# A change to a kernel

A Trainium2 kernel in raw Bass. Each change is traced through the code before it is run; then its result is given, and at the end why.

## The inputs

From the reference program:

~~~python
kernel_name = 'mk_dlrm_tower_d1_rec_r8_b3a1e7'
~~~

The reference program's inputs, by name, type and shape:

~~~text
dense_ctx: float32 [512, 16]
ids: int32 [512, 26]
tbl_0: float32 [12500, 32]
tbl_1: float32 [1250, 32]
tbl_2: float32 [1250, 32]
tbl_3: float32 [1000, 32]
tbl_4: float32 [12500, 32]
tbl_5: float32 [1000, 32]
tbl_6: float32 [1250, 32]
tbl_7: float32 [1250, 32]
tbl_8: float32 [1000, 32]
tbl_9: float32 [12500, 32]
tbl_10: float32 [1000, 32]
tbl_11: float32 [12500, 32]
tbl_12: float32 [125000, 32]
tbl_13: float32 [1000, 32]
tbl_14: float32 [12500, 32]
tbl_15: float32 [125000, 32]
tbl_16: float32 [12500, 32]
tbl_17: float32 [1000, 32]
tbl_18: float32 [1000, 32]
tbl_19: float32 [125000, 32]
tbl_20: float32 [125000, 32]
tbl_21: float32 [12500, 32]
tbl_22: float32 [1000, 32]
tbl_23: float32 [125000, 32]
tbl_24: float32 [125000, 32]
tbl_25: float32 [12500, 32]
W_top1: float32 [272, 512]
b_top1: float32 [512]
W_top2: float32 [512, 256]
b_top2: float32 [256]
W_top3: float32 [256, 1]
L0_rec_W1: float32 [128, 26, 26]
L0_rec_b1: float32 [128]
L0_rec_W2: float32 [128, 128, 26]
L0_rec_b2: float32 [128]
~~~

## The kernel

This version passes the check below. Parts that the changes do not touch are left out, as marked.

~~~python
from contextlib import ExitStack
import concourse.bass as bass
from concourse import mybir
from concourse.alu_op_type import AluOpType as ALU
F32 = mybir.dt.float32
BF16 = mybir.dt.bfloat16
I32 = mybir.dt.int32
ACT = mybir.ActivationFunctionType
AX = mybir.AxisListType
P = 128
NF = 26
NH = NF // 2
K = 32
B = 512
G = B // P
NT = P // 4
PARTS = ((0, NH), (NH, NF - 2), (NF - 2, NF))
Q1 = (NH + 1) // 2
Q2 = NH - Q1
NIN = NH + Q1 * (Q1 - 1) // 2 + Q2 * (Q2 - 1) // 2
SGL = NIN
ONE = SGL + NH
HALF = 64
ACR = HALF
NX = Q1 * Q2
MC = ACR + NX
assert ONE + 2 == HALF
BLK = 4
NB = NT // BLK
L3_AT = 1
OH_AT = (NB + 1, NB + 3)
WARM_CTX, WARM_VA = 9, 7
RING = 3
MIX = NX + NH * NH
PR = NIN + NX + NIN + 1
PR_ACROSS, PR_OWN, PR_ONE = NIN, NIN + NX, PR - 1
GR = NH * NF + NH * NH
GCH = (127, 128, 126, 126)
GC = len(GCH)
GOFF = tuple(sum(GCH[:i]) for i in range(GC))
assert sum(GCH) == GR and GOFF[2] <= NH * NF and GCH[2] == GCH[3]
H = 128
CTX = 16
SLOTS = P // CTX
CTX_SLOTS = ("hi", "mid", "lo", None, "hi", "mid", "hi", None)
D1, D2 = 512, 256
OH = (3, 5, 8, 10)
OH_G = 1
OCT = 8
OR = 1000 // OCT
M1, M2 = D1 // P, D2 // P
def inner_pairs():
    at, out = NH, []
    for q_first, q_end in ((0, Q1), (Q1, NH)):
        for p in range(q_first, q_end - 1):
            n = q_end - 1 - p
            out.append((at, p, p + 1, n))
            at += n
    assert at == NIN
    return out
def build(nc, a, y):
    with ExitStack() as ctx:
        def sb(name, shape, dt=F32):
            return ctx.enter_context(nc.sbuf_tensor(name, shape, dt))
        def sem(name):
            return ctx.enter_context(nc.semaphore(name))
        idx = sb("idx", [P, G, NF], I32)
        emb = sb("emb", [P, G, NF * K])
        L = [sb(f"l_{x}", [P, NT, MC]) for x in "ab"]
        R = sb("r", [P, NT, 4, NF])
        t_a = sb("t_a", [P, NF, P])
        t_b = sb("t_b", [P, NH, P])
        gram = sb("gram", [P, GC, P])
        ident = sb("ident", [P, P])
        w1 = sb("w1", [P, NF, NF])
        w2_room = sb("w2_room", [P, NF * PR])
        prod = w2_room[:, :].rearrange("p (j w) -> p j w", w=PR)
# ... lines 78 to 82 left out
        w1_of = [w1s[:, 0:PR + MIX], w1s[:, PR + NX:]]
        w1g = sb("w1g", [P, GR])
        mix = sb("mix", [P, NF, MIX])
        vh = [sb(f"vh_{x}", [P, NH, MC]) for x in "ab"]
        vh_own = sb("vh_own", [P, NH, P])
        v_a = sb("v_a", [P, NF, H])
        v_b = sb("v_b", [P, NH, H])
        wg = sb("wg", [P, GC, H])
        rows = sb("rows", [10, P])
        cols = sb("cols", [P, 10])
# ... lines 93 to 98 left out
        wt1 = sb("wt1", [P, 2, D1])
        wt1c_in = sb("wt1c_in", [P, D1])
        wt1c_mid = sb("wt1c_mid", [P, D1], BF16)
        wt1c_rest = [sb(f"wt1c_rest{i}", [P, D1]) for i in range(2)]
        wt1c = sb("wt1c", [P, D1], BF16)
        wt2 = sb("wt2", [P, M1, D2])
        z = sb("z", [P, 2, P])
# ... lines 106 to 119 left out
        gram_dram = nc.dram_tensor("gram_scratch", [GR, P], F32, kind="Internal").ap()
        ring = [ctx.enter_context(nc.psum_tensor(f"ring{i}", [P, 512], F32)) for i in range(RING)]
        sg = [ctx.enter_context(nc.psum_tensor(f"sg_{x}", [P, 512], F32)) for x in "ab"]
        sgt = [bank[:, 0:NT * NH].rearrange("p (t f) -> p t f", f=NH) for bank in sg]
        zp = [None, ctx.enter_context(nc.psum_tensor("z2p", [P, 512], F32))[:, 0:P]]
        h1p = ctx.enter_context(nc.psum_tensor("h1p", [P, M1, P], F32))
        h2y = ctx.enter_context(nc.psum_tensor("h2y", [P, 4, P], F32))
# ... lines 127 to 141 left out
        pre_out = sem("pre_out")
        w1_ready = sem("w1_ready")
        vh_mixed = sem("vh_mixed")
        vh_ready = sem("vh_ready")
        zeroed = sem("zeroed")
        singles = sem("singles")
        singles_out = sem("singles_out")
        r_ready = sem("r_ready")
        pairs = sem("pairs")
        t_done = sem("t_done")
        t_out = sem("t_out")
        gram_a_stored = sem("gram_a_stored")
        gram_b_stored = sem("gram_b_stored")
        gram_in = sem("gram_in")
        z2_done = sem("z2_done")
# ... lines 157 to 175 left out
        kb_ready = sem("kb_ready")
        def cut(count, most):
            return [(j, min(most, count - j)) for j in range(0, count, most)]
        pre = [("ctx", 0, 0), ("small", 0, 0)]
        pre += [("mix", x, 1) for x in range(NF)]
        pre += [("wg", 0, 0)]
        pre += [("va", j, n) for j, n in cut(NH, 4)]
        EARLY = len(pre)
        pre += [("vb", j, n) for j, n in cut(NH, 4)]
        LATE = len(pre)
        pre += [("own", j, n) for j, n in cut(NH, 4)]
        at = {b: n for n, b in enumerate(pre)}
        turns = [("pre", n) for n in range(EARLY)] + [("t", n) for n in range(2 * NB)]
        def picks(g):
            return [("oh", (g - OH_G) * 2 + k) for k in range(2)] if OH_G <= g < G else []
        turns += [("pre", n) for n in range(EARLY, LATE)] + picks(1)
        turns += [("pre", n) for n in range(LATE, len(pre))] + [("z1", 0)]
        for g in range(1, G):
            for n in range(2 * NB):
                turns += [("t", 2 * NB * g + n)]
                if n in OH_AT and picks(g + 1):
                    turns += [picks(g + 1)[OH_AT.index(n)]]
            turns += [("z1", g)]
        turn_of = {t: i for i, t in enumerate(turns)}
        def bank_of(kind, n):
            return ring[turn_of[kind, n] % RING]
        def bank_free(kind, n):
            i = turn_of[kind, n] - RING
            if i < 0:
                return None
            old, m = turns[i]
            return {"pre": pre_out, "t": t_out, "z1": z1_ready, "oh": picked_out}[old], m + 1
        h1_tail = [bank[:, 0:P] for bank in ring if bank is not bank_of("z1", G - 1)] + [bank[:, 0:P] for bank in sg]
        MIX_OUT = [at[("mix", NH - 1, 1)] + 1, at[("mix", NF - 1, 1)] + 1]
        def rows_of(g, f0, f1):
            return sum(not (g >= OH_G and f in OH) for f in range(f0, f1))
        block = ctx.enter_context(nc.Block())
        @block.sync
        def _(sp):
            sp.dma_start(idx[:, :, :], a["ids"].rearrange("(g p) f -> p g f", p=P)).then_inc(ids_in, 16)
            sp.dma_start(w2t[:, :, :], a["L0_rec_W2"]).then_inc(w2_in, 16)
            sp.dma_start(w1[:, :, :], a["L0_rec_W1"]).then_inc(w1_in, 16)
            sp.dma_start(wt1[:, :, :], a["W_top1"][0:2 * P, :].rearrange("(c p) n -> p c n", p=P)).then_inc(wt_in, 16)
            for s in range(SLOTS):
                sp.dma_start(wt1c_in[s * CTX:(s + 1) * CTX, :], a["W_top1"][2 * P:2 * P + CTX, :]).then_inc(wt1c_loaded, 16)
            sp.dma_start(wt2[:, :, :], a["W_top2"].rearrange("(c p) n -> p c n", p=P)).then_inc(wt_in, 16)
            sp.dma_start(octet[0:OR, :, :], a["octet_ids"]).then_inc(octet_in, 16)
            sp.dma_start(place_in[:, :, :], a["place_ids"]).then_inc(place_loaded, 16)
            for i, f in enumerate(OH):
                sp.dma_start(small_tbl[0:OR, i, :], a[f"tbl_{f}"].rearrange("(r a) d -> r (a d)", a=OCT)).then_inc(small_in, 16)
            for g in range(G):
                for c, (f0, f1) in enumerate(PARTS):
                    sp.wait_ge(gathered[g][c], 16 * rows_of(g, f0, f1))
                    sp.sem_inc(part_in, 1)
            sp.wait_ge(y_ready, G)
            sp.dma_start(y.rearrange("b o -> o b"), yrow[:, :]).then_inc(y_out, 16)
            sp.wait_ge(y_out, 16)
        @block.gpsimd
        def _(pool):
            pool.memset(ident[:, :], 0.0).then_inc(ident_step, 1)
            pool.wait_ge(ident_step, 1)
            pool.affine_select(out=ident[:, :], in_=ident[:, :], compare_op=ALU.not_equal, fill=1.0, base=0,
                               pattern=[[-1, P]], channel_multiplier=1).then_inc(ident_step, 1)
            pool.iota(iota_p[:, :], pattern=[[0, 1]], base=0, channel_multiplier=1).then_inc(iota_ready, 1)
            pool.iota(iota_a[:, :], pattern=[[1, OCT]], base=0, channel_multiplier=0).then_inc(iota_ready, 1)
            pool.wait_ge(ids_in, 16)
            for g in range(G):
                for f in range(NF):
                    if g >= OH_G and f in OH:
                        continue
                    part = [c for c, (f0, f1) in enumerate(PARTS) if f0 <= f < f1][0]
                    pool.indirect_dma_start(
                        out=emb[:, g, f * K:(f + 1) * K], out_offset=None, in_=a[f"tbl_{f}"][:, :],
                        in_offset=bass.IndirectOffsetOnAxis(ap=idx[:, g, f:f + 1], axis=0),
                    ).then_inc(gathered[g][part], 16)
        @block.vector
        def _(dve):
            dve.memset(ctx_x[:, :, :, :], 0.0).then_inc(ctx_split, 1)
            for c in range(2):
                dve.memset(L[c][:, :, ONE:ONE + 1], 1.0)
                dve.memset(L[c][:, :, ONE + 1:ACR], 0.0)
                dve.memset(vh[c][:, :, SGL:ACR], 0.0)
            dve.memset(vh_own[:, :, 0:HALF], 0.0)
            dve.wait_ge(ctx_loaded, 16)
            x = ctx_in
            for n, part in enumerate(("hi", "mid", "lo")):
# ... lines 262 to 268 left out
                    x = ctx_rest[n]
                last.then_inc(ctx_split, 1)
                dve.wait_ge(ctx_split, 2 * n + 3)
            dve.memset(vh_own[:, :, HALF:P], 0.0)
            dve.memset(R[:, 0:NT // 2, :, :], 0.0)
            dve.wait_ge(w1_in, 16)
            dve.tensor_tensor(w1ab, w1[:, 0:NH, NH:NF], w1[:, NH:NF, 0:NH].rearrange("p v u -> p u v"), ALU.add)
# ... lines 276 to 300 left out
            def mixed(c, x0, x1, quarters):
                first, n = (0, NH * NH) if not quarters else (NH * NH, NX)
                if c == 0:
                    first = NX - first if not quarters else 0
                v = mix[:, c * NH + x0:c * NH + x1, first:first + n]
                return v.rearrange("p x (u v) -> p x u v", v=NH if not quarters else Q2)
            def mixed_terms(c):
                dve.wait_ge(pre_out, MIX_OUT[c])
                def m(x, xn, u, un):
                    v = mixed(c, x, x + xn, False)
                    return v[:, :, u:u + un, :] if c == 0 else v[:, :, :, u:u + un].rearrange("p x j u -> p x u j")
                def sums(dst, x, xn, u, un):
                    return dve.tensor_tensor(dst, m(x, xn, u, un), m(u, un, x, xn).rearrange("p q x j -> p x q j"), ALU.add)
                out = vh[c]
                for p in range(NH):
                    dve.tensor_copy(out[:, :, p], m(p, 1, p, 1).rearrange("p a b j -> p (a b j)"))
                for col, p, q, n in inner_pairs():
                    sums(out[:, :, col:col + n].rearrange("p j (x q) -> p x q j", x=1), p, 1, q, n)
                for p in range(Q1):
                    col = ACR + p * Q2
                    last = sums(out[:, :, col:col + Q2].rearrange("p j (x q) -> p x q j", x=1), p, 1, Q1, Q2)
                last.then_inc(vh_mixed, 1)
            def add_unmixed(c):
                dve.wait_ge(pre_out, MIX_OUT[1])
                dve.wait_ge(vh_mixed, c + 1)
                v, w = vh[c], prod[:, (1 - c) * NH:(2 - c) * NH, :]
                if c == 0:
                    dve.tensor_copy(v[:, :, ONE], w[:, :, PR_ONE])
                dve.tensor_tensor(v[:, :, 0:NIN], v[:, :, 0:NIN], w[:, :, 0:NIN], ALU.add)
                dve.tensor_tensor(v[:, :, ACR:MC], v[:, :, ACR:MC], w[:, :, PR_ACROSS:PR_OWN], ALU.add).then_inc(vh_ready, 1)
            def own_terms(c):
                r = c * HALF
                for quarter, (x0, x1) in enumerate(((0, Q1), (Q1, NH))):
                    js = slice(Q1, NH) if quarter == 0 else slice(0, Q1)
                    def m(x, xn, u, un):
                        v = mixed(c, x, x + xn, True)
                        u -= x0
                        return v[:, :, u:u + un, :] if quarter == 0 else v[:, :, :, u:u + un].rearrange("p x j u -> p x u j")
                    for p in range(x0, x1):
                        dve.tensor_copy(vh_own[:, js, r + p], m(p, 1, p, 1).rearrange("p a b j -> p (a b j)"))
                    for col, p, q, n in inner_pairs():
                        if x0 <= p < x1:
                            last = dve.tensor_tensor(
                                vh_own[:, js, r + col:r + col + n].rearrange("p j (x q) -> p x q j", x=1),
                                m(p, 1, q, n), m(q, n, p, 1).rearrange("p q x j -> p x q j"), ALU.add)
                last.then_inc(vh_mixed, 1)
                dve.wait_ge(vh_mixed, 3 + c)
                v, w = vh_own[:, :, r:r + HALF], prod[:, c * NH:(c + 1) * NH, :]
                if c == 0:
                    dve.tensor_copy(v[:, :, ONE], w[:, :, PR_ONE])
                dve.tensor_tensor(v[:, :, 0:NIN], v[:, :, 0:NIN], w[:, :, PR_OWN:PR_ONE], ALU.add).then_inc(vh_ready, 1)
            def one_hot():
                dve.wait_ge(iota_ready, 2)
                dve.wait_ge(octet_in, 16)
# ... lines 355 to 368 left out
            def pick(g):
                for kind, n in picks(g):
# ... lines 371 to 379 left out
                    dst = emb[:, g, :].rearrange("p (f d) -> p f d", d=K)[:, f0:f1 + 1:f1 - f0, :]
                    dve.tensor_reduce(dst, masked.rearrange("p f a d -> p f d a"), AX.X, ALU.add).then_inc(picked_out, 1)
            def take_part(g, part):
                f0, f1 = PARTS[part]
                c = f0 // NH
                o = f0 - c * NH
                w = f1 - f0
                dve.wait_ge(part_in, 3 * g + part + 1)
                if part == 0 and picks(g):
                    dve.wait_ge(picked_out, picks(g)[-1][1] + 1)
                dve.transpose(sgt[c][:, :, o:o + w].rearrange("p t f -> p f t"),
                              emb[:, g, f0 * K:f1 * K]).then_inc(singles, 1)
                if g > 0 and part < 2:
                    dve.wait_ge(t_done, 2 * NB * (g - 1) + NB * (c + 1))
                dve.wait_ge(singles, 3 * g + part + 1)
                dve.tensor_copy(L[c][:, :, SGL + o:SGL + o + w], sgt[c][:, :, o:o + w]).then_inc(singles_out, 1)
                if g > 0 and part == 0:
                    dve.wait_ge(t_done, 2 * NB * g)
                for q in range(4):
                    s = slice(K * q, K * (q + 1))
                    last = dve.tensor_copy(R[s, :, q, f0:f1], sgt[c][s, :, o:o + w])
                last.then_inc(r_ready, 1)
            def squares(c):
                return dve.tensor_tensor(L[c][:, :, 0:NH], sgt[c], L[c][:, :, SGL:SGL + NH], ALU.mult)
            def products(c, runs):
                for col, p, q, n in runs:
                    last = dve.tensor_tensor(L[c][:, :, col:col + n], sgt[c][:, :, q:q + n],
                                             L[c][:, :, SGL + p:SGL + p + 1].to_broadcast([P, NT, n]), ALU.mult)
                return last
            inner = inner_pairs()
            across = [(ACR + p * Q2, p, Q1, Q2) for p in range(Q1)]
            def build_a(g):
                take_part(g, 0)
                dve.wait_ge(singles_out, 3 * g + 1)
                squares(0)
                products(0, inner + across).then_inc(pairs, 1)
            def build_b(g):
                take_part(g, 1)
                take_part(g, 2)
                dve.wait_ge(singles_out, 3 * g + 3)
                squares(1)
                products(1, inner + across).then_inc(pairs, 1)
            def split_wt1c():
                mid, lo = slice(P // 2, 3 * P // 4), slice(3 * P // 4, P)
                low = slice(P // 2, P)
                dve.wait_ge(wt1c_loaded, 16 * SLOTS)
                dve.tensor_copy(wt1c[:, :], wt1c_in[:, :]).then_inc(wt1c_split, 1)
                dve.wait_ge(wt1c_split, 1)
                dve.tensor_tensor(wt1c_rest[0][low, :], wt1c_in[low, :], wt1c[low, :], ALU.subtract).then_inc(wt1c_split, 1)
                dve.wait_ge(wt1c_split, 2)
                dve.tensor_copy(wt1c[mid, :], wt1c_rest[0][mid, :])
                dve.tensor_copy(wt1c_mid[lo, :], wt1c_rest[0][lo, :]).then_inc(wt1c_split, 1)
                dve.wait_ge(wt1c_split, 3)
                dve.tensor_tensor(wt1c_rest[1][lo, :], wt1c_rest[0][lo, :], wt1c_mid[lo, :], ALU.subtract).then_inc(wt1c_split, 1)
                dve.wait_ge(wt1c_split, 4)
                dve.tensor_copy(wt1c[lo, :], wt1c_rest[1][lo, :]).then_inc(wt1c_split, 1)
# ... lines 436 to 453 left out
        def _(pe):
            def keep_warm(count):
                for _ in range(count):
                    pe.matmul(h1p[:, 0, :], ident[:, :], ident[:, :], start=True, stop=True)
            def prepare(n):
                kind, c, m = pre[n]
                ps = bank_of("pre", n)
                if bank_free("pre", n):
                    pe.wait_ge(*bank_free("pre", n))
                if kind == "small":
                    pe.wait_ge(rows_in, 16 * 5)
                    last = pe.transpose(ps[:, 0:10], rows[:, :], ident[0:10, 0:10])
                elif kind == "ctx":
                    keep_warm(WARM_CTX)
                    pe.wait_ge(ctx_split, 7)
                    for g in range(G):
                        last = pe.transpose(ps[:, g * P:(g + 1) * P], ctx_x[:, g, :, :].rearrange("p s c -> p (s c)"), ident[:, :])
                elif kind == "mix":
                    if c == 0:
                        pe.wait_ge(w1_ready, 3)
                        pe.wait_ge(pre_out, at[("small", 0, 0)] + 1)
                        pe.wait_ge(w2_in, 16)
                    last = pe.matmul(ps[:, 0:PR + MIX], w2t[:, c, :], w1_of[c // NH], start=True, stop=True)
                elif kind == "wg":
                    pe.wait_ge(w1_ready, 4)
                    for i in range(GC):
                        w = GCH[i]
                        last = pe.transpose(ps[0:w, i * H:(i + 1) * H], w1g[:, GOFF[i]:GOFF[i] + w], ident[:, :])
                else:
                    if c == 0:
                        if kind == "va":
                            keep_warm(WARM_VA)
                        pe.wait_ge(vh_ready, {"va": 1, "vb": 2, "own": 4}[kind])
                    v = {"va": vh[0], "vb": vh[1], "own": vh_own}[kind]
                    for i in range(m):
                        last = pe.transpose(ps[0:v.shape[2], i * H:(i + 1) * H], v[:, c + i, :], ident[:, :])
                last.then_inc(pre_done, 1)
            def t_block(g, n, first):
                c, blk = divmod(n, NB)
                if blk == 0:
                    pe.wait_ge(pairs, 2 * g + c + 1)
                    if c == 0:
                        pe.wait_ge(r_ready, 3 * (g + 1))
                pe.wait_ge(*bank_free("t", 2 * NB * g + n))
                ps = bank_of("t", 2 * NB * g + n)
                for i in range(BLK):
                    t = blk * BLK + i
                    last = pe.matmul(ps[0:MC, i * 4 * NF:(i + 1) * 4 * NF], L[c][:, t, :],
                                     R[:, t, :, :].rearrange("p q f -> p (q f)"), start=True, stop=True)
                last.then_inc(t_done, 1)
            def look_up(g, ks=(0, 1)):
                for kind, n in [p for p in picks(g) if p[1] % 2 in ks]:
                    if n == 0:
                        pe.wait_ge(onehot_ready, 1)
                        pe.wait_ge(small_in, 16 * len(OH))
                    pe.wait_ge(*bank_free("oh", n))
                    ps = bank_of("oh", n)
                    for i in range(2):
                        f = 2 * (n % 2) + i
                        last = pe.matmul(ps[:, i * OCT * K:(i + 1) * OCT * K], onehot[0:OR, f, (g - OH_G) * P:(g - OH_G + 1) * P],
                                         small_tbl[0:OR, f, :], start=True, stop=True)
                    last.then_inc(picked, 1)
            def gram_part(g):
                pe.wait_ge(gram_in, 48 * (g + 1))
                pe.wait_ge(*bank_free("z1", g))
                for i in range(GC):
                    w = GCH[i]
                    last = pe.matmul(bank_of("z1", g)[:, 0:P], wg[0:w, i, :], gram[0:w, i, :], start=(i == 0), stop=(i == GC - 1))
                last.then_inc(z1_done, 1)
            def z_group(g, first, tail=False):
                pe.wait_ge(t_out, 2 * NB * g + NB)
                for j in range(NH, NF):
                    pe.matmul(zp[1], v_a[0:MC, j, :], t_a[0:MC, j, :], start=(j == NH), stop=False)
                pe.wait_ge(t_out, 2 * NB * (g + 1))
                if first:
                    pe.wait_ge(pre_out, LATE)
                for j in range(NH):
                    pe.matmul(zp[1], v_b[0:MC, j, :], t_b[0:MC, j, :], start=False, stop=False)
                def own():
                    for j in range(NH):
                        last = pe.matmul(zp[1], v_a[:, j, :], t_a[:, j, :], start=False, stop=(j == NH - 1))
                    last.then_inc(z2_done, 1)
                if first:
                    for n in range(LATE, len(pre)):
                        prepare(n)
                    pe.wait_ge(pre_out, len(pre))
                    gram_part(g)
                    own()
                    return
                if not tail:
                    own()
                    gram_part(g)
                    return
                own()
                gram_part(g)
                pe.wait_ge(z2_ready, g + 1)
                for m in range(M1):
                    pe.matmul(h1_tail[m], wt1c[:, m * P:(m + 1) * P], ctx_t[:, g, :], start=True, stop=False)
                    pe.matmul(h1_tail[m], wt1[:, 1, m * P:(m + 1) * P], z[:, 1, :], start=False, stop=False)
                pe.wait_ge(z1_ready, g + 1)
                for m in range(M1):
                    pe.matmul(h1_tail[m], wt1[:, 0, m * P:(m + 1) * P], z[:, 0, :],
                              start=False, stop=True).then_inc(h1_done, 1)
            def layer1(g):
                pe.wait_ge(z1_ready, g + 1)
                pe.wait_ge(z2_ready, g + 1)
                for m in range(M1):
                    s = slice(m * P, (m + 1) * P)
                    pe.matmul(h1p[:, m, :], wt1c[:, s], ctx_t[:, g, :], start=True, stop=False)
                    pe.matmul(h1p[:, m, :], wt1[:, 0, s], z[:, 0, :], start=False, stop=False)
                    last = pe.matmul(h1p[:, m, :], wt1[:, 1, s], z[:, 1, :], start=False, stop=True)
                last.then_inc(h1_done, 1)
            def layer2(g, out, tail=False):
                for m in range(M2):
                    for kc in range(M1):
                        if m == 0:
                            pe.wait_ge(h1_ready, M1 * g + kc + 1)
                        last = pe.matmul(out[m], wt2[:, kc, m * P:(m + 1) * P], h1[:, kc, :],
                                         start=(kc == 0), stop=(kc == M1 - 1))
                    if tail or m == M2 - 1:
                        last.then_inc(h2_done, 1)
            def layer3(g, out, tail=False):
                if not tail:
                    pe.wait_ge(h2_ready, M2 * (g + 1))
                for kc in range(M2):
                    if tail:
                        pe.wait_ge(h2_ready, M2 * g + kc + 1)
                    last = pe.matmul(out, cols[:, 6 + kc:7 + kc], h2[:, kc, :], start=(kc == 0), stop=(kc == M2 - 1))
                last.then_inc(y_done, 1)
            pe.wait_ge(ident_step, 2)
            for n in range(EARLY):
                prepare(n)
            for n in range(2 * NB):
                t_block(0, n, True)
            for n in range(EARLY, LATE):
                prepare(n)
# ... lines 590 to 593 left out
            for g in range(1, G - 1):
                layer1(g - 1)
                layer2(g - 1, h2p)
                for n in range(2 * NB):
                    t_block(g, n, False)
                    if n == L3_AT:
                        layer3(g - 1, yp)
                    if n in OH_AT:
                        look_up(g + 1, (OH_AT.index(n),))
                z_group(g, False)
            layer1(G - 2)
            layer2(G - 2, h2p)
            for n in range(2 * NB):
                t_block(G - 1, n, False)
                if n == L3_AT:
                    layer3(G - 2, yp)
# ... lines 610 to 614 left out
        def _(act):
# ... lines 616 to 621 left out
            def take_out(n):
# ... lines 623 to 638 left out
                    for i in range(GC):
                        last = act.copy(wg[0:GCH[i], i, :], ps[0:GCH[i], i * H:(i + 1) * H])
                else:
                    r = P if kind == "own" else MC
                    dst = {"va": v_a[0:r, NH + c:NH + c + m, :], "vb": v_b[0:r, c:c + m, :], "own": v_a[:, c:c + m, :]}[kind]
                    last = act.copy(dst.rearrange("p j h -> p (j h)"), ps[0:r, 0:m * H])
                last.then_inc(pre_out, 1)
            for n in range(EARLY):
                take_out(n)
            act.mul(kb[:, :], cols[:, 8:10], float(K)).then_inc(kb_ready, 1)
            act.wait_ge(kb_ready, 1)
            def copy_block(g, n):
                c, blk = divmod(n, NB)
                act.wait_ge(t_done, 2 * NB * g + n + 1)
                src = bank_of("t", 2 * NB * g + n)[:, 0:BLK * 4 * NF].rearrange("p (x j) -> p j x", j=NF)
                s = slice(blk * 4 * BLK, (blk + 1) * 4 * BLK)
                if c == 0:
                    act.copy(t_a[0:MC, :, s], src[0:MC, :, :]).then_inc(t_out, 1)
                else:
                    act.copy(t_b[0:MC, :, s], src[0:MC, 0:NH, :])
                    act.wait_ge(t_out, 2 * NB * g + blk + 1)
                    act.copy(t_a[HALF:P, 0:NH, s], src[0:HALF, NH:NF, :]).then_inc(t_out, 1)
            def gram_a_out(g):
                act.wait_ge(t_out, 2 * NB * g + NB)
                act.dma_start(gram_dram[0:NH * NF, :].rearrange("(u v) b -> u v b", v=NF),
                              t_a[SGL:SGL + NH, :, :]).then_inc(gram_a_stored, 16)
            def gram_turn(g):
                act.wait_ge(t_out, 2 * NB * (g + 1))
                act.dma_start(gram_dram[NH * NF:GR, :].rearrange("(u v) b -> u v b", v=NH),
                              t_a[HALF + SGL:HALF + SGL + NH, 0:NH, :]).then_inc(gram_b_stored, 16)
                act.wait_ge(gram_a_stored, 16 * (g + 1))
                for i in range(2):
                    act.dma_start(gram[0:GCH[i], i, :], gram_dram[GOFF[i]:GOFF[i] + GCH[i], :]).then_inc(gram_in, 16)
                act.wait_ge(gram_b_stored, 16 * (g + 1))
                act.dma_start(gram[0:GCH[2], 2:GC, :],
                              gram_dram[GOFF[2]:GR, :].rearrange("(c p) b -> p c b", c=2)).then_inc(gram_in, 16)
            def z_copy(g, order):
                done, ready = (z1_done, z2_done), (z1_ready, z2_ready)
# ... lines 677 to 680 left out
            def relu1(g):
                act.wait_ge(h1_done, g + 1)
                for m in range(M1):
                    act.activation(h1[:, m, :], h1p[:, m, :], ACT.Relu, bias=cols[:, m:m + 1]).then_inc(h1_ready, 1)
            def relu2(g):
                act.wait_ge(h2_done, g + 1)
                for m in range(M2):
                    act.activation(h2[:, m, :], h2p[m], ACT.Relu, bias=cols[:, 4 + m:5 + m]).then_inc(h2_ready, 1)
            def y_copy(g, src):
                act.wait_ge(y_done, g + 1)
                yg = yrow[:, g * P:(g + 1) * P]
                act.copy(yg.rearrange("o (q t) -> o t q", q=4), src.rearrange("o (t q) -> o t q", q=4)).then_inc(y_ready, 1)
            for n in range(2 * NB):
                copy_block(0, n)
                if n == NB:
                    gram_a_out(0)
            for n in range(EARLY, LATE):
                take_out(n)
            gram_turn(0)
# ... lines 700 to 702 left out
            def group(g):
                relu1(g - 1)
                relu2(g - 1)
                for n in range(2 * NB):
                    copy_block(g, n)
                    if n == NB:
                        gram_a_out(g)
                    if n == L3_AT:
                        y_copy(g - 1, yp)
                gram_turn(g)
# ... lines 713 to 724 left out
_INS = (["dense_ctx", "ids"] + [f"tbl_{f}" for f in range(NF)]
        + ["W_top1", "b_top1", "W_top2", "b_top2", "W_top3", "L0_rec_W1", "L0_rec_b1", "L0_rec_W2", "L0_rec_b2", "octet_ids", "place_ids"])
def kernel(**inputs):
# ... lines 728 to 737 left out
    for name in _INS:
# ... lines 739 to 741 left out
        args[name] = nc.dram_tensor(f"in_{name}", x.shape, _mybir.dt.from_np(x.dtype), kind="ExternalInput").ap()
    y = nc.dram_tensor("out_y", (B, 1), _mybir.dt.float32, kind="ExternalOutput").ap()
# ... lines 744 to 747 left out
~~~

## The check

Each version is built for the chip and then run in the instruction-level simulator with its race detector on. The run must end, and the outputs must be finite and agree with the reference within bounds. A version can fail by a data race, a semaphore race, a deadlock, NaN or inf, wrong values, a read of memory that it has not written, or a refusal by the build. The simulator fills memory that was never written with NaN and refuses most reads of bytes that still belong to an earlier tile.

## Change 1, to the kernel above

~~~diff
--- before.py
+++ after.py
@@ -27,8 +27,11 @@
 assert ONE + 2 == HALF
 BLK = 4
 NB = NT // BLK
+XBLK = 8
+TB = NB + NT // XBLK
+LW = 2 * (HALF + NX)
 L3_AT = 1
-OH_AT = (NB + 1, NB + 3)
+OH_AT = (4, 6)
 WARM_CTX, WARM_VA = 9, 7
 RING = 3
 MIX = NX + NH * NH
@@ -66,10 +69,10 @@
             return ctx.enter_context(nc.semaphore(name))
         idx = sb("idx", [P, G, NF], I32)
         emb = sb("emb", [P, G, NF * K])
-        L = [sb(f"l_{x}", [P, NT, MC]) for x in "ab"]
+        l = sb("l", [P, NT, LW])
         R = sb("r", [P, NT, 4, NF])
-        t_a = sb("t_a", [P, NF, P])
-        t_b = sb("t_b", [P, NH, P])
+        t_in = sb("t_in", [P, NF, P])
+        t_ac = sb("t_ac", [P, NH, P])
         gram = sb("gram", [P, GC, P])
         ident = sb("ident", [P, P])
         w1 = sb("w1", [P, NF, NF])
@@ -83,10 +86,10 @@
         w1_of = [w1s[:, 0:PR + MIX], w1s[:, PR + NX:]]
         w1g = sb("w1g", [P, GR])
         mix = sb("mix", [P, NF, MIX])
-        vh = [sb(f"vh_{x}", [P, NH, MC]) for x in "ab"]
-        vh_own = sb("vh_own", [P, NH, P])
-        v_a = sb("v_a", [P, NF, H])
-        v_b = sb("v_b", [P, NH, H])
+        vh_in = sb("vh_in", [P, NF, P])
+        vh_ac = sb("vh_ac", [P, NH, MC])
+        v_in = sb("v_in", [P, NF, H])
+        v_ac = sb("v_ac", [P, NH, H])
         wg = sb("wg", [P, GC, H])
         rows = sb("rows", [10, P])
         cols = sb("cols", [P, 10])
@@ -99,7 +102,7 @@
         wt1 = sb("wt1", [P, 2, D1])
         wt1c_in = sb("wt1c_in", [P, D1])
         wt1c_mid = sb("wt1c_mid", [P, D1], BF16)
-        wt1c_rest = [sb(f"wt1c_rest{i}", [P, D1]) for i in range(2)]
+        wt1c_rest = [sb("wt1c_rest", [P, D1]), wt1c_in]
         wt1c = sb("wt1c", [P, D1], BF16)
         wt2 = sb("wt2", [P, M1, D2])
         z = sb("z", [P, 2, P])
@@ -144,6 +147,7 @@
         vh_mixed = sem("vh_mixed")
         vh_ready = sem("vh_ready")
         zeroed = sem("zeroed")
+        gap_zeroed = sem("gap_zeroed")
         singles = sem("singles")
         singles_out = sem("singles_out")
         r_ready = sem("r_ready")
@@ -179,20 +183,21 @@
         pre = [("ctx", 0, 0), ("small", 0, 0)]
         pre += [("mix", x, 1) for x in range(NF)]
         pre += [("wg", 0, 0)]
-        pre += [("va", j, n) for j, n in cut(NH, 4)]
         EARLY = len(pre)
-        pre += [("vb", j, n) for j, n in cut(NH, 4)]
+        pre += [("v_ac", j, n) for j, n in cut(NH, 4)]
         LATE = len(pre)
-        pre += [("own", j, n) for j, n in cut(NH, 4)]
+        pre += [("v_in", j, n) for j, n in cut(NH, 4)]
+        LATER = len(pre)
+        pre += [("v_in", NH + j, n) for j, n in cut(NH, 4)]
         at = {b: n for n, b in enumerate(pre)}
-        turns = [("pre", n) for n in range(EARLY)] + [("t", n) for n in range(2 * NB)]
+        turns = [("pre", n) for n in range(EARLY)] + [("t", n) for n in range(TB)]
         def picks(g):
             return [("oh", (g - OH_G) * 2 + k) for k in range(2)] if OH_G <= g < G else []
         turns += [("pre", n) for n in range(EARLY, LATE)] + picks(1)
         turns += [("pre", n) for n in range(LATE, len(pre))] + [("z1", 0)]
         for g in range(1, G):
-            for n in range(2 * NB):
-                turns += [("t", 2 * NB * g + n)]
+            for n in range(TB):
+                turns += [("t", TB * g + n)]
                 if n in OH_AT and picks(g + 1):
                     turns += [picks(g + 1)[OH_AT.index(n)]]
             turns += [("z1", g)]
@@ -209,6 +214,13 @@
         MIX_OUT = [at[("mix", NH - 1, 1)] + 1, at[("mix", NF - 1, 1)] + 1]
         def rows_of(g, f0, f1):
             return sum(not (g >= OH_G and f in OH) for f in range(f0, f1))
+        def lc(c, col, n):
+            o = c * HALF + col if col < HALF else 2 * HALF + c * NX + col - HALF
+            return l[:, :, o:o + n]
+        def vcol(c, js, col, n):
+            if col < HALF:
+                return vh_in[:, js, c * HALF + col:c * HALF + col + n]
+            return vh_ac[:, js, c * HALF + col - HALF:c * HALF + col - HALF + n]
         block = ctx.enter_context(nc.Block())
         @block.sync
         def _(sp):
@@ -252,10 +264,12 @@
         def _(dve):
             dve.memset(ctx_x[:, :, :, :], 0.0).then_inc(ctx_split, 1)
             for c in range(2):
-                dve.memset(L[c][:, :, ONE:ONE + 1], 1.0)
-                dve.memset(L[c][:, :, ONE + 1:ACR], 0.0)
-                dve.memset(vh[c][:, :, SGL:ACR], 0.0)
-            dve.memset(vh_own[:, :, 0:HALF], 0.0)
+                dve.memset(lc(c, ONE, 1), 1.0)
+                dve.memset(lc(c, ONE + 1, 1), 0.0)
+                dve.memset(vh_in[:, c * NH:(c + 1) * NH, c * HALF:(c + 1) * HALF], 0.0)
+                dve.memset(vh_in[:, (1 - c) * NH:(2 - c) * NH, c * HALF + SGL:(c + 1) * HALF], 0.0)
+            dve.memset(vh_ac[:, :, NX:HALF], 0.0)
+            dve.memset(t_ac[P // 4:HALF, :, :], 0.0).then_inc(gap_zeroed, 1)
             dve.wait_ge(ctx_loaded, 16)
             x = ctx_in
             for n, part in enumerate(("hi", "mid", "lo")):
@@ -269,7 +283,6 @@
                     x = ctx_rest[n]
                 last.then_inc(ctx_split, 1)
                 dve.wait_ge(ctx_split, 2 * n + 3)
-            dve.memset(vh_own[:, :, HALF:P], 0.0)
             dve.memset(R[:, 0:NT // 2, :, :], 0.0)
             dve.wait_ge(w1_in, 16)
             dve.tensor_tensor(w1ab, w1[:, 0:NH, NH:NF], w1[:, NH:NF, 0:NH].rearrange("p v u -> p u v"), ALU.add)
@@ -311,44 +324,44 @@
                     return v[:, :, u:u + un, :] if c == 0 else v[:, :, :, u:u + un].rearrange("p x j u -> p x u j")
                 def sums(dst, x, xn, u, un):
                     return dve.tensor_tensor(dst, m(x, xn, u, un), m(u, un, x, xn).rearrange("p q x j -> p x q j"), ALU.add)
-                out = vh[c]
+                js = slice((1 - c) * NH, (2 - c) * NH)
                 for p in range(NH):
-                    dve.tensor_copy(out[:, :, p], m(p, 1, p, 1).rearrange("p a b j -> p (a b j)"))
+                    dve.tensor_copy(vcol(c, js, p, 1).rearrange("p j o -> p (j o)"), m(p, 1, p, 1).rearrange("p a b j -> p (a b j)"))
                 for col, p, q, n in inner_pairs():
-                    sums(out[:, :, col:col + n].rearrange("p j (x q) -> p x q j", x=1), p, 1, q, n)
+                    sums(vcol(c, js, col, n).rearrange("p j (x q) -> p x q j", x=1), p, 1, q, n)
                 for p in range(Q1):
-                    col = ACR + p * Q2
-                    last = sums(out[:, :, col:col + Q2].rearrange("p j (x q) -> p x q j", x=1), p, 1, Q1, Q2)
+                    last = sums(vcol(c, slice(0, NH), ACR + p * Q2, Q2).rearrange("p j (x q) -> p x q j", x=1), p, 1, Q1, Q2)
                 last.then_inc(vh_mixed, 1)
             def add_unmixed(c):
                 dve.wait_ge(pre_out, MIX_OUT[1])
                 dve.wait_ge(vh_mixed, c + 1)
-                v, w = vh[c], prod[:, (1 - c) * NH:(2 - c) * NH, :]
+                js, w = slice((1 - c) * NH, (2 - c) * NH), prod[:, (1 - c) * NH:(2 - c) * NH, :]
+                v, x = vcol(c, js, 0, NIN), vcol(c, slice(0, NH), ACR, NX)
                 if c == 0:
-                    dve.tensor_copy(v[:, :, ONE], w[:, :, PR_ONE])
-                dve.tensor_tensor(v[:, :, 0:NIN], v[:, :, 0:NIN], w[:, :, 0:NIN], ALU.add)
-                dve.tensor_tensor(v[:, :, ACR:MC], v[:, :, ACR:MC], w[:, :, PR_ACROSS:PR_OWN], ALU.add).then_inc(vh_ready, 1)
+                    dve.tensor_copy(vcol(c, js, ONE, 1), w[:, :, PR_ONE:PR])
+                dve.tensor_tensor(v, v, w[:, :, 0:NIN], ALU.add)
+                dve.tensor_tensor(x, x, w[:, :, PR_ACROSS:PR_OWN], ALU.add).then_inc(vh_ready, 1)
             def own_terms(c):
-                r = c * HALF
                 for quarter, (x0, x1) in enumerate(((0, Q1), (Q1, NH))):
-                    js = slice(Q1, NH) if quarter == 0 else slice(0, Q1)
+                    js = slice(c * NH + Q1, c * NH + NH) if quarter == 0 else slice(c * NH, c * NH + Q1)
                     def m(x, xn, u, un):
                         v = mixed(c, x, x + xn, True)
                         u -= x0
                         return v[:, :, u:u + un, :] if quarter == 0 else v[:, :, :, u:u + un].rearrange("p x j u -> p x u j")
                     for p in range(x0, x1):
-                        dve.tensor_copy(vh_own[:, js, r + p], m(p, 1, p, 1).rearrange("p a b j -> p (a b j)"))
+                        dve.tensor_copy(vcol(c, js, p, 1).rearrange("p j o -> p (j o)"), m(p, 1, p, 1).rearrange("p a b j -> p (a b j)"))
                     for col, p, q, n in inner_pairs():
                         if x0 <= p < x1:
                             last = dve.tensor_tensor(
-                                vh_own[:, js, r + col:r + col + n].rearrange("p j (x q) -> p x q j", x=1),
+                                vcol(c, js, col, n).rearrange("p j (x q) -> p x q j", x=1),
                                 m(p, 1, q, n), m(q, n, p, 1).rearrange("p q x j -> p x q j"), ALU.add)
                 last.then_inc(vh_mixed, 1)
                 dve.wait_ge(vh_mixed, 3 + c)
-                v, w = vh_own[:, :, r:r + HALF], prod[:, c * NH:(c + 1) * NH, :]
+                js, w = slice(c * NH, (c + 1) * NH), prod[:, c * NH:(c + 1) * NH, :]
+                v = vcol(c, js, 0, NIN)
                 if c == 0:
-                    dve.tensor_copy(v[:, :, ONE], w[:, :, PR_ONE])
-                dve.tensor_tensor(v[:, :, 0:NIN], v[:, :, 0:NIN], w[:, :, PR_OWN:PR_ONE], ALU.add).then_inc(vh_ready, 1)
+                    dve.tensor_copy(vcol(c, js, ONE, 1), w[:, :, PR_ONE:PR])
+                dve.tensor_tensor(v, v, w[:, :, PR_OWN:PR_ONE], ALU.add).then_inc(vh_ready, 1)
             def one_hot():
                 dve.wait_ge(iota_ready, 2)
                 dve.wait_ge(octet_in, 16)
@@ -390,21 +403,21 @@
                 dve.transpose(sgt[c][:, :, o:o + w].rearrange("p t f -> p f t"),
                               emb[:, g, f0 * K:f1 * K]).then_inc(singles, 1)
                 if g > 0 and part < 2:
-                    dve.wait_ge(t_done, 2 * NB * (g - 1) + NB * (c + 1))
+                    dve.wait_ge(t_done, TB * g)
                 dve.wait_ge(singles, 3 * g + part + 1)
-                dve.tensor_copy(L[c][:, :, SGL + o:SGL + o + w], sgt[c][:, :, o:o + w]).then_inc(singles_out, 1)
+                dve.tensor_copy(lc(c, SGL + o, w), sgt[c][:, :, o:o + w]).then_inc(singles_out, 1)
                 if g > 0 and part == 0:
-                    dve.wait_ge(t_done, 2 * NB * g)
+                    dve.wait_ge(t_done, TB * g)
                 for q in range(4):
                     s = slice(K * q, K * (q + 1))
                     last = dve.tensor_copy(R[s, :, q, f0:f1], sgt[c][s, :, o:o + w])
                 last.then_inc(r_ready, 1)
             def squares(c):
-                return dve.tensor_tensor(L[c][:, :, 0:NH], sgt[c], L[c][:, :, SGL:SGL + NH], ALU.mult)
+                return dve.tensor_tensor(lc(c, 0, NH), sgt[c], lc(c, SGL, NH), ALU.mult)
             def products(c, runs):
                 for col, p, q, n in runs:
-                    last = dve.tensor_tensor(L[c][:, :, col:col + n], sgt[c][:, :, q:q + n],
-                                             L[c][:, :, SGL + p:SGL + p + 1].to_broadcast([P, NT, n]), ALU.mult)
+                    last = dve.tensor_tensor(lc(c, col, n), sgt[c][:, :, q:q + n],
+                                             lc(c, SGL + p, 1).to_broadcast([P, NT, n]), ALU.mult)
                 return last
             inner = inner_pairs()
             across = [(ACR + p * Q2, p, Q1, Q2) for p in range(Q1)]
@@ -412,13 +425,14 @@
                 take_part(g, 0)
                 dve.wait_ge(singles_out, 3 * g + 1)
                 squares(0)
-                products(0, inner + across).then_inc(pairs, 1)
+                products(0, inner + across).then_inc(pairs, 2)
             def build_b(g):
                 take_part(g, 1)
                 take_part(g, 2)
                 dve.wait_ge(singles_out, 3 * g + 3)
                 squares(1)
-                products(1, inner + across).then_inc(pairs, 1)
+                products(1, inner).then_inc(pairs, 1)
+                products(1, across).then_inc(pairs, 1)
             def split_wt1c():
                 mid, lo = slice(P // 2, 3 * P // 4), slice(3 * P // 4, P)
                 low = slice(P // 2, P)
@@ -480,26 +494,33 @@
                         w = GCH[i]
                         last = pe.transpose(ps[0:w, i * H:(i + 1) * H], w1g[:, GOFF[i]:GOFF[i] + w], ident[:, :])
                 else:
-                    if c == 0:
-                        if kind == "va":
-                            keep_warm(WARM_VA)
-                        pe.wait_ge(vh_ready, {"va": 1, "vb": 2, "own": 4}[kind])
-                    v = {"va": vh[0], "vb": vh[1], "own": vh_own}[kind]
+                    if kind == "v_ac":
+                        pe.wait_ge(vh_ready, 2)
+                    else:
+                        pe.wait_ge(vh_ready, 3 if c < NH else 4)
+                    v = {"v_ac": vh_ac, "v_in": vh_in}[kind]
                     for i in range(m):
                         last = pe.transpose(ps[0:v.shape[2], i * H:(i + 1) * H], v[:, c + i, :], ident[:, :])
                 last.then_inc(pre_done, 1)
             def t_block(g, n, first):
-                c, blk = divmod(n, NB)
-                if blk == 0:
-                    pe.wait_ge(pairs, 2 * g + c + 1)
-                    if c == 0:
-                        pe.wait_ge(r_ready, 3 * (g + 1))
-                pe.wait_ge(*bank_free("t", 2 * NB * g + n))
-                ps = bank_of("t", 2 * NB * g + n)
-                for i in range(BLK):
-                    t = blk * BLK + i
-                    last = pe.matmul(ps[0:MC, i * 4 * NF:(i + 1) * 4 * NF], L[c][:, t, :],
-                                     R[:, t, :, :].rearrange("p q f -> p (q f)"), start=True, stop=True)
+                if n == 0:
+                    pe.wait_ge(pairs, 4 * g + 3)
+                    pe.wait_ge(r_ready, 3 * (g + 1))
+                elif n == NB:
+                    pe.wait_ge(pairs, 4 * (g + 1))
+                pe.wait_ge(*bank_free("t", TB * g + n))
+                ps = bank_of("t", TB * g + n)
+                if n < NB:
+                    for i in range(BLK):
+                        t = n * BLK + i
+                        last = pe.matmul(ps[:, i * 4 * NF:(i + 1) * 4 * NF], l[:, t, 0:P],
+                                         R[:, t, :, :].rearrange("p q f -> p (q f)"), start=True, stop=True)
+                else:
+                    for i in range(XBLK):
+                        t = (n - NB) * XBLK + i
+                        s = slice(i * 4 * NH, (i + 1) * 4 * NH)
+                        pe.matmul(ps[0:NX, s], l[:, t, P:P + NX], R[:, t, :, NH:NF], start=True, stop=True)
+                        last = pe.matmul(ps[HALF:HALF + NX, s], l[:, t, P + NX:LW], R[:, t, :, 0:NH], start=True, stop=True)
                 last.then_inc(t_done, 1)
             def look_up(g, ks=(0, 1)):
                 for kind, n in [p for p in picks(g) if p[1] % 2 in ks]:
@@ -521,30 +542,36 @@
                     last = pe.matmul(bank_of("z1", g)[:, 0:P], wg[0:w, i, :], gram[0:w, i, :], start=(i == 0), stop=(i == GC - 1))
                 last.then_inc(z1_done, 1)
             def z_group(g, first, tail=False):
-                pe.wait_ge(t_out, 2 * NB * g + NB)
-                for j in range(NH, NF):
-                    pe.matmul(zp[1], v_a[0:MC, j, :], t_a[0:MC, j, :], start=(j == NH), stop=False)
-                pe.wait_ge(t_out, 2 * NB * (g + 1))
+                def inner(j0, j1, start=False, stop=False):
+                    for j in range(j0, j1):
+                        last = pe.matmul(zp[1], v_in[:, j, :], t_in[:, j, :], start=(start and j == j0), stop=(stop and j == j1 - 1))
+                    return last
+                def across(start=False, stop=False):
+                    for j in range(NH):
+                        last = pe.matmul(zp[1], v_ac[0:MC, j, :], t_ac[0:MC, j, :], start=(start and j == 0), stop=(stop and j == NH - 1))
+                    return last
                 if first:
+                    pe.wait_ge(t_out, TB * (g + 1))
                     pe.wait_ge(pre_out, LATE)
-                for j in range(NH):
-                    pe.matmul(zp[1], v_b[0:MC, j, :], t_b[0:MC, j, :], start=False, stop=False)
-                def own():
-                    for j in range(NH):
-                        last = pe.matmul(zp[1], v_a[:, j, :], t_a[:, j, :], start=False, stop=(j == NH - 1))
-                    last.then_inc(z2_done, 1)
-                if first:
-                    for n in range(LATE, len(pre)):
+                    across(start=True)
+                    for n in range(LATE, LATER):
                         prepare(n)
+                    pe.wait_ge(pre_out, LATER)
+                    inner(0, NH)
+                    for n in range(LATER, len(pre)):
+                        prepare(n)
+                    gram_part(g)
                     pe.wait_ge(pre_out, len(pre))
-                    gram_part(g)
-                    own()
+                    inner(NH, NF, stop=True).then_inc(z2_done, 1)
                     return
+                pe.wait_ge(t_out, TB * g + NB)
+                inner(0, NF, start=True)
+                pe.wait_ge(t_out, TB * (g + 1))
                 if not tail:
-                    own()
+                    across(stop=True).then_inc(z2_done, 1)
                     gram_part(g)
                     return
-                own()
+                across(stop=True).then_inc(z2_done, 1)
                 gram_part(g)
                 pe.wait_ge(z2_ready, g + 1)
                 for m in range(M1):
@@ -583,7 +610,7 @@
             pe.wait_ge(ident_step, 2)
             for n in range(EARLY):
                 prepare(n)
-            for n in range(2 * NB):
+            for n in range(TB):
                 t_block(0, n, True)
             for n in range(EARLY, LATE):
                 prepare(n)
@@ -594,7 +621,7 @@
             for g in range(1, G - 1):
                 layer1(g - 1)
                 layer2(g - 1, h2p)
-                for n in range(2 * NB):
+                for n in range(TB):
                     t_block(g, n, False)
                     if n == L3_AT:
                         layer3(g - 1, yp)
@@ -603,7 +630,7 @@
                 z_group(g, False)
             layer1(G - 2)
             layer2(G - 2, h2p)
-            for n in range(2 * NB):
+            for n in range(TB):
                 t_block(G - 1, n, False)
                 if n == L3_AT:
                     layer3(G - 2, yp)
@@ -639,8 +666,8 @@
                     for i in range(GC):
                         last = act.copy(wg[0:GCH[i], i, :], ps[0:GCH[i], i * H:(i + 1) * H])
                 else:
-                    r = P if kind == "own" else MC
-                    dst = {"va": v_a[0:r, NH + c:NH + c + m, :], "vb": v_b[0:r, c:c + m, :], "own": v_a[:, c:c + m, :]}[kind]
+                    r, dst = (MC, v_ac) if kind == "v_ac" else (P, v_in)
+                    dst = dst[0:r, c:c + m, :]
                     last = act.copy(dst.rearrange("p j h -> p (j h)"), ps[0:r, 0:m * H])
                 last.then_inc(pre_out, 1)
             for n in range(EARLY):
@@ -648,24 +675,25 @@
             act.mul(kb[:, :], cols[:, 8:10], float(K)).then_inc(kb_ready, 1)
             act.wait_ge(kb_ready, 1)
             def copy_block(g, n):
-                c, blk = divmod(n, NB)
-                act.wait_ge(t_done, 2 * NB * g + n + 1)
-                src = bank_of("t", 2 * NB * g + n)[:, 0:BLK * 4 * NF].rearrange("p (x j) -> p j x", j=NF)
-                s = slice(blk * 4 * BLK, (blk + 1) * 4 * BLK)
-                if c == 0:
-                    act.copy(t_a[0:MC, :, s], src[0:MC, :, :]).then_inc(t_out, 1)
+                act.wait_ge(t_done, TB * g + n + 1)
+                ps = bank_of("t", TB * g + n)
+                if n < NB:
+                    act.copy(t_in[:, :, n * 4 * BLK:(n + 1) * 4 * BLK],
+                             ps[:, 0:BLK * 4 * NF].rearrange("p (x j) -> p j x", j=NF)).then_inc(t_out, 1)
                 else:
-                    act.copy(t_b[0:MC, :, s], src[0:MC, 0:NH, :])
-                    act.wait_ge(t_out, 2 * NB * g + blk + 1)
-                    act.copy(t_a[HALF:P, 0:NH, s], src[0:HALF, NH:NF, :]).then_inc(t_out, 1)
-            def gram_a_out(g):
-                act.wait_ge(t_out, 2 * NB * g + NB)
+                    if g == 0 and n == NB:
+                        act.wait_ge(gap_zeroed, 1)
+                    src = ps[:, 0:XBLK * 4 * NH].rearrange("p (x j) -> p j x", j=NH)
+                    s = slice((n - NB) * 4 * XBLK, (n - NB + 1) * 4 * XBLK)
+                    act.copy(t_ac[0:NX, :, s], src[0:NX, :, :])
+                    act.copy(t_ac[HALF:HALF + NX, :, s], src[HALF:HALF + NX, :, :]).then_inc(t_out, 1)
+            def gram_out(g):
+                act.wait_ge(t_out, TB * g + NB)
                 act.dma_start(gram_dram[0:NH * NF, :].rearrange("(u v) b -> u v b", v=NF),
-                              t_a[SGL:SGL + NH, :, :]).then_inc(gram_a_stored, 16)
+                              t_in[SGL:SGL + NH, :, :]).then_inc(gram_a_stored, 16)
+                act.dma_start(gram_dram[NH * NF:GR, :].rearrange("(u v) b -> u v b", v=NH),
+                              t_in[HALF + SGL:HALF + SGL + NH, NH:NF, :]).then_inc(gram_b_stored, 16)
             def gram_turn(g):
-                act.wait_ge(t_out, 2 * NB * (g + 1))
-                act.dma_start(gram_dram[NH * NF:GR, :].rearrange("(u v) b -> u v b", v=NH),
-                              t_a[HALF + SGL:HALF + SGL + NH, 0:NH, :]).then_inc(gram_b_stored, 16)
                 act.wait_ge(gram_a_stored, 16 * (g + 1))
                 for i in range(2):
                     act.dma_start(gram[0:GCH[i], i, :], gram_dram[GOFF[i]:GOFF[i] + GCH[i], :]).then_inc(gram_in, 16)
@@ -690,10 +718,10 @@
                 act.wait_ge(y_done, g + 1)
                 yg = yrow[:, g * P:(g + 1) * P]
                 act.copy(yg.rearrange("o (q t) -> o t q", q=4), src.rearrange("o (t q) -> o t q", q=4)).then_inc(y_ready, 1)
-            for n in range(2 * NB):
+            for n in range(TB):
                 copy_block(0, n)
                 if n == NB:
-                    gram_a_out(0)
+                    gram_out(0)
             for n in range(EARLY, LATE):
                 take_out(n)
             gram_turn(0)
@@ -703,10 +731,10 @@
             def group(g):
                 relu1(g - 1)
                 relu2(g - 1)
-                for n in range(2 * NB):
+                for n in range(TB):
                     copy_block(g, n)
                     if n == NB:
-                        gram_a_out(g)
+                        gram_out(g)
                     if n == L3_AT:
                         y_copy(g - 1, yp)
                 gram_turn(g)
~~~

### Trace

1. Hunks in order.
   - Constants: XBLK = 8, TB = 8 + 32/8 = 12, LW = 2·(64+42) = 212, OH_AT = (4, 6).
   - Buffers: `l`, `t_in`, `t_ac`, `vh_in`, `vh_ac`, `v_in`, `v_ac` replace the a/b pairs. `wt1c_rest[1]` becomes `wt1c_in`. Semaphore `gap_zeroed` is new.
   - `pre`/`turns`: `v_ac`, then two `v_in` runs (boundary LATER), with TB t-blocks per group. Helpers `lc` and `vcol` are new.
   - Vector: memsets, mixed/own terms, `take_part` waits, `pairs` increments (+2, +1, +1).
   - PE: `prepare`, `t_block`, `z_group`, loop lengths.
   - ACT: `take_out`, `copy_block`, `gram_out`, `gram_turn`, loops.

2. Space. `l` is 32·212·4 = 27136 bytes, equal to the two old L tensors. `t_in` and `t_ac` equal the old pair. The vh tensors go from 17680 to 13312 + 5512 = 18824 bytes (+1144), and `wt1c_rest` saves 2048. SBUF shrinks by 904 bytes. PSUM is unchanged.

3. Columns of `l`. `lc(c, col, n)` gives c·64+col below 64, otherwise 128+42c+col−64. For c=0: squares and inner 0..48, singles 49..61, one 62, zero 63, across 128..169. For c=1: 64..127 and 170..211. Every column that `l[:, t, 0:P]`, `P:P+NX` and `P+NX:LW` read has a writer.

4. Is `l` overwritten while PE reads it? `take_part` waits `t_done >= TB * g` for parts 0 and 1. Each group gives 12 increments, so g=1 waits 12 and g=3 waits 36: every block of the previous group. Matmuls complete in program order, as the Trainium skill states on the TensorEngine page. Part 2, squares and products come later on the same queue. No overlap.

5. `pairs`: `build_a` adds 2, `build_b` adds 1 after inner and 1 after across. `t_block` at n=0 waits 4g+3 (3, 7, 15 for g=0, 1, 3) and at n=8 waits 4g+4. Could 3 be met without b's inner half? One group gives 2, 3, 4 from one in-order engine, and group g+1 starts behind `t_done`. No. Is +2 legal on a compute instruction? The Trainium overview gives 1 as the compute increment, but nothing printed shows the builder refusing 2; this stays a risk.

6. `t_block` outputs. Inner: 4·104 = 416 columns. Across: 8·52 = 416 columns, at partitions 0..41 and 64..105. Starts 0 and 64 are column-tile starts, and 42 columns from 64 fit a 64-wide tile. Row tiling is full in both, so the row-tile collision does not arise. Every matmul has start=True and nothing accumulates, so cleared bits do no harm. The moving operand `R[:, t, :, NH:NF]` is [P, 4, 13] against a flat 52-column output: equal counts, though the builder's shape rule is not visible.

7. ACT copies. n=0..7 fill `t_in` samples 16n..16n+15. n=8..11 fill `t_ac` samples 32(n−8)..+31 on rows 0..41 and 64..105. Both are indexed 4t+q, consistently. Does z read rows 42..63 unwritten? `dve.memset(t_ac[P // 4:HALF, :, :], 0.0)` writes 32..63. ACT waits `gap_zeroed` before its first write, which orders the overlap at 32..41 and, through `t_out`, the PE read. `v_ac` rows 42..63 are transposes of `vh_ac[:, :, NX:HALF]`, memset to zero.

8. `vh_in` writers. j 0..12: columns 0..48 from own(0), 64..112 from mixed(1). j 13..25: columns 0..48 from mixed(0), 64..112 from own(1). The memsets cover 49..63 and 113..127 of the mixed halves and all of the own halves. The ONE column is filled for both j halves at c=0. The ctx_split waits on the same in-order engine separate these memsets from the later writes. `prepare` needs own(0) and mixed(1) for c<13, which is vh_ready 3, and own(1) for c≥13, which is 4; the `vh_mixed` thresholds 1..4 fix that order.
   `rearrange("p j o -> p (j o)")` merges a trailing size-1 dimension. The printed `(a b j)` also merges size-1 dimensions whose strides differ, so refusal looks unlikely, though not excluded.

9. z accumulation. Group 0: across(start), inner(0,13), inner(13,26, stop). Others: inner(start), across(stop). The only start on z2p is the first matmul, and the intervening `prepare` and `gram_part` use ring banks. Terms: a's across rows meet f=13+j and b's meet f=j, in both `vh_ac` and `R`. Values agree. Waits LATE, LATER and len(pre) precede the matching reads of `v_ac` and `v_in`.

10. Reuse of `t_in` and `t_ac`. `copy_block(g, 0)` waits t_done 12g+1. PE issues that t-block after `z_group(g-1)` in the printed loop, so the reads are over. The store DMAs read `t_in` too; `gram_turn` waits both stored semaphores before the next group. `gram_dram` being rewritten in g+1: `gram_part(g)` waited gram_in 48(g+1) before PE went on to those t-blocks. The b store now reads rows 113..125, j 13..25, all present at t_out 12g+8. The removed wait on 2·NB·(g+1) protected the old late copy, which no longer exists.

11. Ring. In a middle group: t4, oh, t5, t6, oh, t7, t8, t9. t9 reuses the second oh bank and waits picked_out. The pick has to precede `build_a(g+1)`, which waits picked_out, and needs no t_done. The first pick of a group needs look_up at n=4, which needs build_b(g); the old index 9 needed build_b(g) as well, so a vector order that worked still works. Prelude: pre LATE+1 waits picked_out 1, and later ones wait pre_out; `z1 0` follows the last pre in turn order and in issue. The vector main order, PE lines 590-593 and ACT lines 700-702 are left out.

12. `wt1c_rest[1]` = `wt1c_in`. It is written after `wt1c_split >= 3`, while its readers finished at 1 and 2. Both inputs start at partition 96. Safe.

13. Tail: `h1_tail` uses the two ring banks not holding z1, plus the sg banks. PE has waited t_out 48 and pairs 16, so blocks are evacuated and sgt readers are finished. `take_out` picks rows 106 or 128, matching `v.shape[2]`.

14. Weighing: no race, cycle or wrong index appears. The riskiest new access is PE reading `t_ac` rows 42..63, closed by `act.wait_ge(gap_zeroed, 1)` together with t_out. What remains is a possible build refusal: increment 2, the three-dimensional moving operand, or the size-1 merge. The forecast is a pass.

Verdict before the run: it passes the check (chance of passing: 80 in 100).

### Result

The version passed the check. It also gave the right result on a Trainium2 chip.

## Why change 1 passed

A near version read memory that it had not written, or went out of bounds:

~~~text
RuntimeError: Attempt to read data for sbuf tensor vh_in (id: 20) accessed memory that's partially uninitialized
~~~

From that version to this one:

~~~diff
--- before.py
+++ after.py
@@ -267,5 +267,6 @@
                 dve.memset(lc(c, ONE, 1), 1.0)
                 dve.memset(lc(c, ONE + 1, 1), 0.0)
-                dve.memset(vh_in[:, :, c * HALF + SGL:(c + 1) * HALF], 0.0)
+                dve.memset(vh_in[:, c * NH:(c + 1) * NH, c * HALF:(c + 1) * HALF], 0.0)
+                dve.memset(vh_in[:, (1 - c) * NH:(2 - c) * NH, c * HALF + SGL:(c + 1) * HALF], 0.0)
             dve.memset(vh_ac[:, :, NX:HALF], 0.0)
             dve.memset(t_ac[P // 4:HALF, :, :], 0.0).then_inc(gap_zeroed, 1)
~~~

The easiest place to break was the in-place add in `own_terms`: `dve.tensor_tensor(v, v, w[:, :, PR_OWN:PR_ONE], ALU.add)`, with `v = vcol(c, js, 0, NIN)` over all 13 j. It reads 49 columns, but the copies and sums before it write only part of them. With Q1 = 7 and Q2 = 6, quarter 0 writes its 7 + 21 = 28 columns only at the half's j 7..12. Quarter 1 writes its 6 + 15 = 21 columns only at j 0..6. The other blocks have no mixed term and must already be zero.

`dve.memset(vh_in[:, c * NH:(c + 1) * NH, c * HALF:(c + 1) * HALF], 0.0)` zeroes both own blocks whole, as `dve.memset(vh_own[:, :, 0:HALF], 0.0)` and the removed `HALF:P` memset did. The near version zeroed only columns 49..63 and 113..127, for every j. Its message says that a read of `vh_in` was "partially uninitialized". It names no instruction; likely it is this add in `own_terms(0)`. In the mixed halves the copies (13 columns) and the sums (36) cover every j and all 49 columns, so the pad memset suffices.

The deciding rule comes from the code and the message: an in-place add reads its destination, so every element needs an earlier write. On the chip, the passing version gave the right result.

The trace in hindsight. The forecast was right. Step 8 decided it: it credits the memsets with "all of the own halves", which is true. Yet it never says that `own_terms` writes half-blocks and then adds in place, so why the full memset is needed stays unseen, and step 14 ranks `t_ac` rows 42..63 as riskiest instead. Step 11 is false: "pre LATE+1 waits picked_out 1, and later ones wait pre_out". With RING = 3, pre LATE+2 reuses the second pick's bank and waits `picked_out` 2; `pre_out` applies from LATE+3. This is harmless. Step 11 also leaned on left-out main-order lines. The result settles the doubts of steps 5, 6 and 8: the increment of 2, the three-dimensional moving operand and the size-1 merge all build.

To carry over. When separate buffers are merged and their blanket memsets are split, list for each in-place add the exact block it reads, and check that the narrower writes plus the new memsets cover it. Blocks that the add reads and no loop pass writes need the zeroing.
